# A change to a kernel

A Trainium2 kernel in raw Bass. Each change is traced through the code before it is run; then its result is given, and at the end why.

## The inputs

The reference program's inputs, by name, type and shape:

~~~text
x: float32 [100000, 128]
src: int32 [50000]
dst: int32 [50000]
edge_attr_16: float32 [50000, 16]
edge_weight: float32 [50000]
L0_gnn_Ws: float32 [3, 128, 128]
L0_gnn_bs: float32 [3, 128]
L0_gnn_gammas: float32 [3, 128]
L0_gnn_betas: float32 [3, 128]
L1_gnn_wpool1: float32 [128, 128]
L1_gnn_bpool1: float32 [128]
L1_gnn_wself1: float32 [128, 128]
L1_gnn_weve1: float32 [128, 128]
L1_gnn_wconv1: float32 [2]
L1_gnn_bconv1: float32 [1]
L1_gnn_bias1: float32 [128]
L1_gnn_wpool2: float32 [128, 128]
L1_gnn_bpool2: float32 [128]
L1_gnn_wself2: float32 [128, 128]
L1_gnn_weve2: float32 [128, 128]
L1_gnn_wconv2: float32 [2]
L1_gnn_bconv2: float32 [1]
L1_gnn_bias2: float32 [128]
L2_gnn_W1_l: float32 [128, 128]
L2_gnn_W1_r: float32 [128, 128]
L2_gnn_b1: float32 [128]
L2_gnn_W2_l: float32 [128, 128]
L2_gnn_W2_r: float32 [128, 128]
L2_gnn_b2: float32 [128]
L3_gnn_Wl: float32 [128, 128]
L3_gnn_bl: float32 [128]
L3_gnn_Wr: float32 [128, 128]
L3_gnn_br: float32 [128]
L3_gnn_We: float32 [16, 128]
L3_gnn_att: float32 [4, 32]
L3_gnn_bias: float32 [128]
L3_gnn_gamma: float32 [128]
L3_gnn_beta: float32 [128]
~~~

## The kernel

This version passes the check below. Parts that the changes do not touch are left out, as marked.

~~~python
from contextlib import ExitStack
import concourse.bass as bass
from concourse import mybir
F32 = mybir.dt.float32
I32 = mybir.dt.int32
U8 = mybir.dt.uint8
ALU = mybir.AluOpType
ACT = mybir.ActivationFunctionType
AX = mybir.AxisListType
P = 128
D = 128
T = 8
H = 4
CH = P * T
HALF = CH // 2
BN_EPS = 1e-5
# ... lines 17 to 22 stand in the diff
    def __init__(self, n_nodes, n_edges):
        self.n, self.e = n_nodes, n_edges
        self.node_chunks = -(-n_nodes // CH)
        self.edge_chunks = -(-n_edges // CH)
        self.edge_tiles = self.edge_chunks * T
        self.edges_padded = self.edge_chunks * CH
        self.node_pairs, self.edge_pairs = self.node_chunks // 2, self.edge_chunks // 2
        assert self.node_chunks % 2 == 0 and self.edge_chunks % 2 == 1 and self.edge_pairs > 2
        self.last_nodes = n_nodes - (self.node_chunks - 1) * CH
        assert self.last_nodes % T == 0 and n_nodes < FAR
        self.last_rows = self.last_nodes // T
    def rows(self, c):
        return self.last_rows if isinstance(c, int) and c == self.node_chunks - 1 else P
def used_before(c, lag):
    return not isinstance(c, int) or c >= lag
# ... lines 38 to 45 left out
def node_rows(t, c, sh):
    if isinstance(c, int) and c == sh.node_chunks - 1:
        part = t[0:sh.last_nodes, :]
    elif isinstance(c, int):
        part = t[sh.n - CH * (c + 1):sh.n - CH * c, :]
    else:
        part = t[bass.ds((sh.n - CH) - c * CH, CH), :]
    return part.rearrange("(p j) f -> p j f", j=T)
# ... lines 54 to 63 left out
    def sb(self, name, shape, dt=F32):
        return self.stack.enter_context(self.nc.sbuf_tensor(f"{self.name}_{name}", shape, dt))
# ... lines 66 to 73 left out
def spread_slots(ap, shape):
    return ap.unsqueeze(1).to_broadcast(shape)
def spread_features(ap, shape):
    return ap.unsqueeze(2).to_broadcast(shape)
# ... lines 78 to 92 left out
def load_constants(nc, a, k):
# ... lines 94 to 106 left out
    rows = {"gcn_b0": a["L0_gnn_bs"][0], "gcn_b1": a["L0_gnn_bs"][1], "gcn_b2": a["L0_gnn_bs"][2],
            "eve_b1": a["L1_gnn_bias1"], "eve_b2": a["L1_gnn_bias2"], "eve_r1": a["L1_gnn_bias1"], "eve_r2": a["L1_gnn_bias2"],
            "sage_b1": a["L2_gnn_b1"], "sage_b2": a["L2_gnn_b2"],
            "gat_b": a["L3_gnn_bias"], "blb_row": a["L3_gnn_bl"], "gat_gamma": a["L3_gnn_gamma"], "gat_beta": a["L3_gnn_beta"]}
    heads, width = a["L3_gnn_att"].shape
    with Phase(nc, "const") as ph:
# ... lines 113 to 134 left out
        with nc.Block() as block:
# ... lines 136 to 156 left out
            def _(pe):
                pe.wait_ge(loaded, 16 * len(loads))
                pe.wait_ge(ident_made, 1)
                for i, n in enumerate(turned):
# ... lines 161 to 169 left out
            def _(dve):
                for i, n in enumerate(turned):
# ... lines 172 to 208 left out
def index_tables(nc, a, k, dram, sh):
# ... lines 210 to 212 left out
    with Phase(nc, "index") as ph:
# ... lines 214 to 222 left out
        zero = ph.sb("zero", [P, sh.node_chunks * T])
# ... lines 224 to 227 left out
        filled = ph.sem("filled")
# ... lines 229 to 242 left out
        with nc.Block() as block:
            @block.gpsimd
            def _(pool):
                pool.memset(ints["src"][:, :, :], 0).then_inc(filled, 1)
                pool.memset(ints["dst"][:, :, :], FAR).then_inc(filled, 1)
                pool.memset(ints["prev"][:, :, :], -1).then_inc(filled, 1)
                pool.memset(flts["ew"][:, :, :], 0.0).then_inc(filled, 1)
                pool.memset(k["first_dst"][:, :], -1).then_inc(filled, 1)
                pool.memset(zero[:, :], 0.0).then_inc(filled, 1)
                pool.memset(no_run[:, :], 0).then_inc(filled, 1)
                pool.memset(k["edge_idx"][:, sh.edge_chunks, :, :], 0).then_inc(filled, 1)
                pool.memset(k["ready"][:, :], sh.n - 1).then_inc(filled, 1)
                pool.memset(k["dst_idx"][:, sh.edge_tiles:], 0).then_inc(filled, 1)
# ... lines 256 to 258 left out
            def _(sp):
                sp.wait_ge(filled, 10)
# ... lines 261 to 268 left out
                sp.dma_start(dram["degree"].rearrange("(p c) o -> p (c o)", p=P), zero[:, :]).then_inc(zeroed, 16)
                whole = (groups - 1) * P * P
                for i, (rows, out) in enumerate(((dst_rows, dp[1:1 + sh.edges_padded]), (ew_rows, dram["edge_ew"]),
# ... lines 272 to 278 left out
                sp.dma_start(k["ready"][0:1, 2:2 + firsts].unsqueeze(2), each, allow_slow_non_contiguous=True).then_inc(firsts_in, 16)
# ... lines 280 to 282 left out
            def _(dve):
# ... lines 284 to 294 left out
                for i, n in enumerate(order):
# ... lines 296 to 319 left out
            def _(pe):
                def turn_rows(i):
# ... lines 322 to 325 left out
                    for g, r in enumerate(rows_of):
# ... lines 327 to 329 left out
                for i, n in enumerate(order):
                    if i >= 2:
                        pe.wait_ge(in_sb, i - 1)
                    for g, r in enumerate(rows_of):
# ... lines 334 to 343 left out
def tiles_of(h):
    return range(H * h, H * h + H)
# ... lines 346 to 396 left out
class GatNodes:
    def __init__(self, ph, k, dram, sh, table, out):
        self.ph, self.k, self.sums_dram, self.sh, self.table, self.out = ph, k, dram["sums_gat"], sh, table, out
# ... lines 400 to 412 left out
    def load(self, sp, m, scattered):
        ph, sh = self.ph, self.sh
        for b in range(2):
            c = m * 2 + b
            sp.wait_ge(self.z1_done[b], m + 1)
            sp.sem_inc(ph.gate, 1)
            sp.wait_ge(self.xb_done[b], m + 1)
            sp.sem_inc(ph.gate, 1)
            sp.dma_start(self.x[b][0:sh.rows(c), :, :], node_rows(self.table, c, sh)).then_inc(self.x_in[b], 16)
        for s, n in enumerate(scattered):
            if not isinstance(n, int) or n > 0:
                sp.wait_ge(ph.scattered[s], 16 * T * n)
                sp.sem_inc(ph.gate, 1)
        for b in range(2):
            c = m * 2 + b
            sp.dma_start(self.sums[b][0:sh.rows(c), :, :], node_rows(self.sums_dram, c, sh)).then_inc(self.sums_in[b], 16)
# ... lines 429 to 433 left out
    def norm1(self, act, m, b, between=None):
        n = self.sh.rows(m * 2 + b)
        act.wait_ge(self.ln1[b].ready, m + 1)
        self.ln1[b].apply(act, self.z2[b], self.z1[b], n, 0, H)
        if between:
            between.take_root(act, m, self.k["ln_eps"])
        self.ln1[b].apply(act, self.z2[b], self.z1[b], n, H, T).then_inc(self.normed[b], 1)
    def norm2(self, act, m, b, n, between=None):
        act.wait_ge(self.ln2[b].ready, m + 1)
        act.wait_ge(self.stored[b], 16 * m + 16)
        self.ln2[b].apply(act, self.o[b], self.z2[b], n, 0, H)
        if between:
            between.take_root(act, m, self.k["ln_eps"])
        self.ln2[b].apply(act, self.o[b], self.z2[b], n, H, T).then_inc(self.out_ready[b], 1)
    def store(self, act, m, b):
        c = m * 2 + b
        act.dma_start(node_rows(self.out, c, self.sh), self.o[b][0:self.sh.rows(c), :, :]).then_inc(self.stored[b], 16)
    def store_before(self, act, m):
        act.wait_ge(self.out_ready[1], m + 1)
        act.sem_inc(self.ph.gate, 1)
        if isinstance(m, int):
# ... lines 455 to 460 left out
    def scalar(self, act, m, scattered):
# ... lines 462 to 490 left out
    def add_beta(self, dve, m, b):
        n = self.sh.rows(m * 2 + b)
        dve.tensor_tensor(self.xb[b][0:n, :, :], self.x[b][0:n, :, :], spread_slots(self.k["gat_beta"][0:n, :], [n, T, D]),
                          ALU.add).then_inc(self.xb_done[b], 1)
    def mult_gamma(self, dve, m, b):
        n = self.sh.rows(m * 2 + b)
        dve.wait_ge(self.normed[b], m + 1)
        dve.tensor_tensor(self.z2[b][0:n, :, :], self.z2[b][0:n, :, :], spread_slots(self.k["gat_gamma"][0:n, :], [n, T, D]),
# ... lines 499 to 504 left out
    def vector(self, dve, m, scattered):
# ... lines 506 to 547 left out
class Norm:
    def __init__(self, ph, name, slots, newton=False, copies=1):
# ... lines 550 to 552 left out
        self.root = ph.sb(f"{name}_root", [P, slots])
# ... lines 554 to 586 left out
    def solve_scale(self, dve, turn, copy=0):
        base, t, scale = turn * self.steps, self.tmp, self.scale[copy]
        if not self.newton:
            dve.wait_ge(self.rooted, turn + 1)
            dve.reciprocal(scale[:, :], self.root[:, :]).then_inc(self.step, 1)
# ... lines 592 to 594 left out
    def take_root(self, act, turn, eps):
        act.wait_ge(self.var_ready, turn + 1)
        act.activation(self.root[:, :], self.tmp[:, 1, :], ACT.Sqrt, bias=eps[:, 0:1], scale=1.0 / D).then_inc(self.rooted, 1)
# ... lines 598 to 603 left out
class NodePhase(Phase):
    def __init__(self, nc, name, sh, streams, out):
        super().__init__(nc, name)
        self.sh, self.streams, self.out_dram = sh, streams, out
    def __enter__(self):
# ... lines 609 to 611 left out
        self.gate = self.sem("gate")
        self.out_ready = self.sem("out_ready")
        return self
    def load_program(self, sp, free):
        def step(c, b, q):
            n = self.sh.rows(c)
            for name, src in self.streams.items():
                if used_before(c, 2):
                    for sem, per in free[name]:
                        sp.wait_ge(sem, per * (c - 1))
                        sp.sem_inc(self.gate, 1)
                sp.dma_start(self.buf[name][b][0:n, :, :], node_rows(src, c, self.sh)).then_inc(self.landed[name][b], 16)
        self.node_sweep(sp, step)
    def node_sweep(self, eng, step):
        sweep(eng, self.sh.node_chunks, self.sh.node_chunks - 1, step)
    def have(self, eng, name, b, q):
        eng.wait_ge(self.landed[name][b], 16 * q + 16)
def norm_nodes(nc, k, dram, sh, name, table, x0, out, scale_row, shift_row):
    pairs = sh.node_pairs
    with NodePhase(nc, name, sh, {"y": table, "x0": x0}, out) as ph:
# ... lines 632 to 647 left out
        with nc.Block() as block:
# ... lines 649 to 652 left out
            def _(pool):
                def step(c, b, q):
# ... lines 655 to 657 left out
                    pool.tensor_tensor(x, x, spread_slots(shift_row[0:n, :], [n, T, D]), ALU.add).then_inc(shifted, 1)
                ph.node_sweep(pool, step)
            @block.vector
            def _(dve):
                def unit(m, par):
                    for c, b, i, n in chunks(m, par):
                        ph.have(dve, "y", b, m)
                        if not isinstance(m, int) or m >= 2:
                            dve.wait_ge(ph.out_ready, c - 3)
                        dve.tensor_tensor(z[i][0:n, :, :], ph.buf["y"][b][0:n, :, :], spread_slots(scale_row[0:n, :], [n, T, D]),
# ... lines 668 to 678 left out
            def _(act):
                def unit(m, par):
                    ln.take_root(act, m, k["ln_eps"])
                    act.wait_ge(ln.ready, m + 1)
                    for c, b, i, n in chunks(m, par):
                        if not isinstance(m, int) or m >= 2:
                            act.wait_ge(stored[i], (m - par) * 8)
                        ln.apply(act, o[i], z[i], n, b * T, copy=par).then_inc(ph.out_ready, 1)
                    for c, b, i, n in chunks(m, par):
                        act.wait_ge(ph.out_ready, c + 1)
                        act.dma_start(node_rows(out, c, sh), o[i][0:n, :, :]).then_inc(stored[i], 16)
# ... lines 690 to 692 left out
def merged_sweep(eng, k, sh, edge_unit, node_unit, first_behind=2):
    full, last = sh.edge_pairs, sh.node_pairs - 1
    def ready(j):
        at = slice(j, j + 1) if isinstance(j, int) else bass.ds(j, 1)
        return eng.value_load(k["ready"][0:1, at], min_val=0, max_val=last)
    def nodes(first, end, scattered):
        with eng.If(first < end):
            with eng.Fori(first, end) as m:
                node_unit(m, scattered)
# ... lines 702 to 705 left out
    def unit(par, q):
        j = 2 * q + par
        edge_unit(j, par, q, 4, 4 if not isinstance(j, int) or j else 0)
# ... lines 709 to 729 left out
class Conv(Phase):
    def __init__(self, nc, name, k, dram, sh, table, sums, out, streams, turn_banks, out_banks, fill=None, wide=D):
        super().__init__(nc, name)
        self.fill_table, self.fill_row = fill if fill else (None, None)
        self.wide = wide
        self.k, self.dram, self.sh, self.table, self.out_dram, self.streams = k, dram, sh, table, out, streams
        self.node_sums, self.turn_banks, self.out_banks = sums, turn_banks, out_banks
    def __enter__(self):
        super().__enter__()
        self.rows = [self.sb(f"rows{b}", [P, T, self.wide]) for b in range(4)]
# ... lines 740 to 742 left out
        self.gate = self.sem("gate")
        self.slots = self.sem("slots")
        self.gathered = [self.sem(f"gathered{b}") for b in range(4)]
        self.scattered = [self.sem(f"scattered{b}") for b in range(4)]
# ... lines 747 to 761 left out
        self.filled = self.sem("filled")
# ... lines 763 to 769 left out
    def pool_program(self, pool):
        sh, k = self.sh, self.k
        nodes_end = pool.to_reg(sh.n - 1)
        def copy_indices(c, s):
            pool.tensor_copy(self.idx[s][:, :], k["edge_idx"][:, bass.ds(c, 1), :, :].rearrange("p o a t -> p (o a t)")).then_inc(self.slots, 1)
        def gather(c, s):
            b = s % 4
            if used_before(c, 4):
                pool.wait_ge(self.e_turned, 2 * c - 6)
                pool.sem_inc(self.gate, 1)
                if self.wide > D:
                    pool.wait_ge(self.src_taken, c - 3)
                    pool.sem_inc(self.gate, 1)
            pool.wait_ge(self.slots, c + 1)
            pool.sem_inc(self.gate, 1)
            for t in range(T):
                pool.indirect_dma_start(self.rows[b][:, t, :], None, self.table[:, :],
                                        bass.IndirectOffsetOnAxis(self.idx[s][:, t:t + 1], 0)).then_inc(self.gathered[b], 16)
        def scatter(c, s):
            b = s % 4
            pool.wait_ge(self.e_out_read, 2 * c + 2)
            pool.sem_inc(self.gate, 1)
            for t in range(T):
                pool.indirect_dma_start(self.node_sums[:, :], bass.IndirectOffsetOnAxis(self.idx[s][:, T + t:T + t + 1], 0),
                                        self.result[b][:, t, :], None, bounds_check=nodes_end,
                                        oob_is_err=False).then_inc(self.scattered[b], 16)
        def step(q, s):
            c = 8 * q + s
            if not isinstance(c, int) or c + 2 < sh.edge_chunks:
                if used_before(c, 6):
                    pool.wait_ge(self.scattered[(s + 2) % 4], (2 * q + ((s - 6) // 4 + 1)) * (16 * T))
                    pool.sem_inc(self.gate, 1)
# ... lines 802 to 817 left out
        for b in range(4):
            pool.wait_ge(self.scattered[b], 16 * T * ((sh.edge_chunks + 3 - b) // 4))
    def turn_half(self, pe, j, par, q, i, free):
# ... lines 821 to 825 left out
        for n in range(H):
            mm = pe.transpose(bank[:, n * P:(n + 1) * P], self.rows[b][:, H * (i % 2) + n, 0:D], self.k["ident"][:, :])
        mm.then_inc(self.e_turned, 1)
    def multiply_half(self, pe, j, i, lhs, weight):
# ... lines 830 to 832 left out
        for n in range(H):
            mm = pe.matmul(bank[:, n * D:(n + 1) * D], lhs[:, n * P:(n + 1) * P], weight[:, :], start=True, stop=True)
        mm.then_inc(self.e_multiplied, 1)
    def result_half(self, par, i):
        return self.result[2 * par + i // 2][:, H * (i % 2):H * (i % 2) + H, :]
    def edge_out(self, i):
        return self.e_out[i % self.out_banks][:, :].rearrange("p (t f) -> p t f", f=D)
    def result_free(self, eng, par, q, i):
        if i % 2 == 0 and (not isinstance(q, int) or q >= 1):
            eng.wait_ge(self.scattered[2 * par + i // 2], 16 * T * q)
    def load_nodes(self, sp, m, scattered):
        for name in sorted(self.streams, key=lambda name: name == "sums"):
            for b in range(2):
                c = m * 2 + b
                if name == "y":
                    sp.wait_ge(self.nodes_turned, 2 * m + b + 1)
                    sp.sem_inc(self.gate, 1)
                if name in self.used:
                    sp.wait_ge(self.used[name], 2 * m + b + 1)
                    sp.sem_inc(self.gate, 1)
                if name == "sums" and b == 0:
                    for s, n in enumerate(scattered):
                        if not isinstance(n, int) or n > 0:
                            sp.wait_ge(self.scattered[s], 16 * T * n)
                            sp.sem_inc(self.gate, 1)
                sp.dma_start(self.buf[name][b][0:self.sh.rows(c), :, :],
                             node_rows(self.streams[name], c, self.sh)).then_inc(self.landed[name][b], 16)
        if self.fill_table is not None:
            for b in range(2):
                c = m * 2 + b
                n = self.sh.rows(c)
                sp.dma_start(node_rows(self.fill_table, c, self.sh),
                             spread_slots(self.fill_row[0:n, :], [n, T, D])).then_inc(self.filled, 16)
    def all_filled(self, sp):
        if self.fill_table is not None:
            sp.wait_ge(self.filled, 16 * self.sh.node_chunks)
    def have(self, eng, name, m, b):
        eng.wait_ge(self.landed[name][b], 16 * m + 16)
    def turn_nodes(self, pe, m):
        for i in range(4):
# ... lines 873 to 876 left out
            for t in range(H):
                mm = pe.transpose(self.n_turn[i % 2][:, t * P:t * P + n], self.buf["y"][i // 2][0:n, H * (i % 2) + t, :],
                                  self.k["ident"][0:n, 0:n])
            mm.then_inc(self.n_turned, 1)
    def multiply_nodes(self, pe, m, weight, between=None):
        for i in range(4):
# ... lines 883 to 887 left out
            for t in range(H):
# ... lines 889 to 910 left out
    def store_before(self, act, m, out):
        act.wait_ge(self.finished, 2 * m + 2)
        act.sem_inc(self.gate, 1)
        if isinstance(m, int):
# ... lines 915 to 921 left out
    def store_pair(self, act, m, out):
        for b in range(2):
            c = m * 2 + b
            act.dma_start(node_rows(self.out_dram, c, self.sh), out[b][0:self.sh.rows(c), :, 0:D]).then_inc(self.stored[b], 16)
# ... lines 926 to 932 left out
def scan_start(eng, done, states, g, i):
    if isinstance(g, int) and g == 0:
# ... lines 935 to 937 left out
class GcnEdges:
    def __init__(self, ph, weight, bias, scale_shift):
        self.ph, self.weight, self.bias, self.scale_shift = ph, weight, bias, scale_shift
# ... lines 941 to 956 left out
    def sync(self, sp, j, par, q, halves, back):
        for b in range(halves // 2):
            if not isinstance(j, int) or j >= 1:
                sp.wait_ge(self.weighted, 4 * j + 2 * b - 2)
                sp.sem_inc(self.ph.gate, 1)
            sp.dma_start(self.w_all[b][:, :], self.weights[bass.ds(j * (2 * CH) + b * CH, CH)].partition_broadcast(P)).then_inc(self.w_in[b], 16)
# ... lines 963 to 977 left out
    def take_src_dinv(self, act, j, par, q, halves):
        for b in range(halves // 2):
            act.wait_ge(self.ph.gathered[2 * par + b], 16 * T * q + 16 * T)
            act.activation(self.src_dinv[:, bass.ds(j * (2 * T) + b * T, T)], self.ph.rows[2 * par + b][:, :, D], ACT.Copy).then_inc(self.ph.src_taken, 1)
# ... lines 982 to 999 left out
        ph, ss = self.ph, self.scale_shift
# ... lines 1001 to 1010 left out
        ph, g = self.ph, 4 * j + i
# ... lines 1012 to 1022 left out
    def vector(self, dve, j, par, q, halves, back):
        ph = self.ph
# ... lines 1025 to 1027 left out
        if back:
            wait_from(dve, ph.e_out_read, 4 * j - 4)
            dve.tensor_copy(self.scales[:, 0:back * H], ph.k["dinv_slot"][:, bass.ds((j - 1) * (2 * T), back * H)]).then_inc(self.scales_set, 1)
        for i in range(4):
# ... lines 1032 to 1038 left out
            if i < halves:
                dve.wait_ge(self.weighted, g + 1)
                start = scan_start(dve, self.summed, self.sums, g, i)
                dve.tensor_tensor_scan(self.sums[:, i, :], ph.k["same_run"][:, bass.ds(j * (4 * HALF) + i * HALF, HALF)],
# ... lines 1043 to 1045 left out
def result_of_tiles(dve, ph, par, q, i, scales, bias):
    par, q = before(par, q)
    ph.result_free(dve, par, q, i)
    for t in range(H):
        ins = dve.scalar_tensor_tensor(out=ph.result_half(par, i)[:, t, :], in0=ph.edge_out(i)[:, t, :],
                                       scalar=scales[:, i * H + t:i * H + t + 1], in1=bias[:, :], op0=ALU.mult, op1=ALU.add)
    ins.then_inc(ph.e_out_read, 1)
class EveEdges:
    def __init__(self, ph, no):
        k = ph.k
        self.ph = ph
# ... lines 1057 to 1069 left out
        ph = self.ph
# ... lines 1071 to 1095 left out
    def scalar(self, act, j, par, q, halves, back):
        ph = self.ph
# ... lines 1098 to 1110 left out
        def begin(i):
            g = 4 * j + i
            wait_from(act, self.lo_done, g - 1)
            act.sem_inc(ph.gate, 1)
            act.activation(self.begin[:, i % 2, :], ph.k["same_run"][:, bass.ds(j * (4 * HALF) + i * HALF, HALF)], ACT.Copy,
# ... lines 1116 to 1128 left out
    def vector(self, dve, j, par, q, halves, back):
        ph = self.ph
        def result(jj, p, n, i):
            dve.wait_ge(ph.e_multiplied, 4 * jj + i + 1)
            ph.result_free(dve, p, n, i)
            dve.tensor_tensor(ph.result_half(p, i), ph.edge_out(i), spread_slots(self.bias[:, :], [P, H, D]), ALU.add).then_inc(ph.e_out_read, 1)
# ... lines 1135 to 1139 left out
        def scans(i):
# ... lines 1141 to 1144 left out
            dve.tensor_tensor_scan(self.hi[:, i % 2, :], ph.k["same_run"][:, bass.ds(j * (4 * HALF) + i * HALF, HALF)], self.pT[:, i % 2, :],
# ... lines 1146 to 1167 left out
class SageEdges:
    def __init__(self, ph, weight, bias):
        self.ph, self.weight, self.bias = ph, weight, bias
# ... lines 1171 to 1186 left out
    def vector(self, dve, j, par, q, halves, back):
        ph = self.ph
        if back:
            wait_from(dve, ph.e_out_read, 4 * j - 4)
            dve.tensor_copy(self.scales[:, 0:back * H], ph.k["inv_count"][:, bass.ds((j - 1) * (2 * T), back * H)]).then_inc(self.scales_set, 1)
        for i in range(4):
# ... lines 1193 to 1197 left out
            if i < halves:
                dve.wait_ge(ph.e_turned, g + 1)
                start = scan_start(dve, self.summed, self.sums, g, i)
                dve.tensor_tensor_scan(self.sums[:, i, :], ph.k["same_run"][:, bass.ds(j * (4 * HALF) + i * HALF, HALF)],
                                       ph.e_turn[i % ph.turn_banks][:, :], start, ALU.mult, ALU.add).then_inc(self.summed, 1)
class GcnNodes:
    def __init__(self, ph, no, scale_shift, next_scale_shift, as_rows):
        self.ph, self.no, self.scale_shift, self.next_ss, self.as_rows = ph, no, scale_shift, next_scale_shift, as_rows
# ... lines 1206 to 1226 left out
    def tensor(self, pe, m, scattered):
        ph = self.ph
# ... lines 1229 to 1237 left out
    def tensor_end(self, pe):
        last = self.ph.sh.node_chunks - 2
# ... lines 1240 to 1245 left out
    def scalar(self, act, m, scattered):
        ph = self.ph
# ... lines 1248 to 1250 left out
        ph = self.ph
# ... lines 1252 to 1260 left out
    def vector(self, dve, m, scattered):
        ph, k = self.ph, self.ph.k
        dve.wait_ge(ph.n_out_read, 4 * m + 2)
        for b in range(2):
            n = ph.sh.rows(m * 2 + b)
            column = bass.ds((ph.sh.node_chunks - 1) - m * 2 - b, 1)
# ... lines 1267 to 1271 left out
        for i in range(4):
# ... lines 1273 to 1280 left out
            for t in range(H):
                tt = H * (i % 2) + t
# ... lines 1283 to 1293 left out
    def vector_end(self, dve):
        ph, k, sh = self.ph, self.ph.k, self.ph.sh
        gamma, beta = k[f"gamma{self.no}"], k[f"beta{self.no}"]
        mean, sq, var, m2, root = (self.small[:, i:i + 1] for i in range(5))
        ss, step, gram = self.next_ss, self.bn_step, self.gram
        dve.wait_ge(self.gram_done, sh.node_chunks + 3)
# ... lines 1300 to 1309 left out
        rsqrt(dve, root, var, sq, self.root_step, 0)
        dve.tensor_tensor(ss[:, 0:1], root, gamma[:, :], ALU.mult).then_inc(step, 1)
# ... lines 1312 to 1316 left out
        if self.last:
# ... lines 1318 to 1321 left out
            dve.wait_ge(self.gram_done, sh.node_chunks + 5)
# ... lines 1323 to 1325 left out
class LinearNodes:
    def __init__(self, ph, weight, finish):
        self.ph, self.weight, self.finish = ph, weight, finish
# ... lines 1329 to 1337 left out
    def tensor(self, pe, m, scattered):
# ... lines 1339 to 1349 left out
    def vector(self, dve, m, scattered):
        ph = self.ph
# ... lines 1352 to 1361 left out
        for i in range(4):
            b = i // 2
            n = ph.sh.rows(m * 2 + b)
            half = slice(H * (i % 2), H * (i % 2) + H)
# ... lines 1366 to 1396 left out
    def scalar(self, act, m, scattered):
# ... lines 1398 to 1400 left out
        ph = self.ph
# ... lines 1402 to 1415 left out
    k, sh = ph.k, ph.sh
# ... lines 1417 to 1442 left out
def gcn_conv(nc, k, dram, sh, name, no, table, x0, out, scale_shift, next_scale_shift, as_rows=None, fill=None):
# ... lines 1444 to 1448 left out
    with Conv(nc, name, k, dram, sh, gathered, sums, out, streams, turn_banks=2, out_banks=1, fill=fill, wide=wide) as ph:
        run_conv(nc, ph, GcnEdges(ph, k[f"gcn{no}"], k[f"gcn_b{no}"], scale_shift),
                 GcnNodes(ph, no, scale_shift, next_scale_shift, as_rows))
def eve_conv(nc, k, dram, sh, name, no, table, out, finish, x0=None, fill=None):
    sums = dram["sums_eve%d" % no]
    streams = {"y": table, "sums": sums} | ({"x0": x0} if x0 is not None else {})
    with Conv(nc, name, k, dram, sh, table, sums, out, streams, turn_banks=1, out_banks=1, fill=fill) as ph:
        run_conv(nc, ph, EveEdges(ph, no), LinearNodes(ph, k[f"self{no}"], finish))
def sage_conv(nc, k, dram, sh, name, no, table, out, finish, x0=None, fill=None):
    sums = dram["sums_sage%d" % no]
    streams = {"y": table, "sums": sums} | ({"x0": x0} if x0 is not None else {})
    with Conv(nc, name, k, dram, sh, table, sums, out, streams, turn_banks=2, out_banks=2, fill=fill) as ph:
        run_conv(nc, ph, SageEdges(ph, k[f"sage_l{no}"], k[f"sage_b{no}"]), LinearNodes(ph, k[f"sage_r{no}"], finish))
class Degrees(Phase):
    def __init__(self, nc, k, dram, sh, x, out, fill):
        super().__init__(nc, "deg")
        self.k, self.dram, self.sh, self.x_dram, self.out_dram = k, dram, sh, x, out
        self.fill_table, self.fill_row = fill
    def __enter__(self):
        super().__enter__()
        tiles = self.sh.edge_tiles
        self.pairs = [self.sb(f"pairs{b}", [2, 2 * CH]) for b in range(2)]
        self.sums = [self.sb(f"sums{b}", [2, CH]) for b in range(2)]
        self.both_tab = self.sb("both_tab", [P, tiles, 2])
        self.e_lift, self.e_pos, self.e_root, self.e_inv = (self.sb(n, [P, tiles]) for n in ("e_lift", "e_pos", "e_root", "e_inv"))
        self.deg_slot = [self.sb(f"deg_slot{b}", [P, T]) for b in range(4)]
        self.place_slot = [self.sb(f"place_slot{b}", [P, T], I32) for b in range(8)]
        self.sums_bank = [self.ps(f"sums_bank{b}", [P, T, 2]) for b in range(2)]
        self.x = [self.sb(f"x{b}", [P, T, D]) for b in range(2)]
        self.xs = [self.sb(f"xs{b}", [P, T, WIDE]) for b in range(2)]
        self.deg, self.lift, self.pos, self.root, self.inv, self.dinv = (
            self.sb(n, [P, 2, T]) for n in ("deg", "lift", "pos", "root", "inv", "dinv"))
        self.gate = self.sem("gate")
        self.constants_set = self.sem("constants_set")
        self.mask_in, self.ew_in = self.pair("mask_in"), self.pair("ew_in")
        self.summed, self.turned = self.sem("summed"), self.sem("turned")
        self.deg_ready, self.counts_ready, self.place_set = self.sem("deg_ready"), self.sem("counts_ready"), self.sem("place_set")
        self.scattered = [self.sem(f"scattered{b}") for b in range(4)]
        self.e_lifted, self.e_rooted, self.e_step = self.sem("e_lifted"), self.sem("e_rooted"), self.sem("e_step")
        self.x_in, self.deg_in, self.stored = self.pair("x_in"), self.pair("deg_in"), self.pair("stored")
        self.deg_read, self.lifted, self.rooted = self.sem("deg_read"), self.sem("lifted"), self.sem("rooted")
        self.inverted, self.dinv_ready = self.sem("inverted"), self.sem("dinv_ready")
        self.low_scaled, self.high_scaled = self.pair("low_scaled"), self.pair("high_scaled")
        self.filled = self.sem("filled")
        return self
    def grant(self, pool):
        pool.sem_inc(self.deg_read, 1)
        for b in range(2):
            pool.sem_inc(self.low_scaled[b], 1)
            pool.sem_inc(self.high_scaled[b], 1)
            pool.sem_inc(self.stored[b], 16)
    def pool_program(self, pool):
        sh, k = self.sh, self.k
        nodes_end = pool.to_reg(sh.n - 1)
        def copy_places(c, s):
            pool.tensor_copy(self.place_slot[s][:, :], k["edge_idx"][:, bass.ds(c, 1), 1, :].rearrange("p o t -> p (o t)")).then_inc(self.place_set, 1)
        def step(q, s):
            c, b = 8 * q + s, s % 4
            if not isinstance(c, int) or c + 2 < sh.edge_chunks:
                if used_before(c, 6):
                    pool.wait_ge(self.scattered[(s + 2) % 4], (2 * q + ((s - 6) // 4 + 1)) * (16 * T))
                    pool.sem_inc(self.gate, 1)
                copy_places(c + 2, (s + 2) % 8)
            pool.wait_ge(self.place_set, c + 1)
            pool.sem_inc(self.gate, 1)
            pool.wait_ge(self.deg_ready, c + 1)
            pool.sem_inc(self.gate, 1)
            for t in range(T):
                pool.indirect_dma_start(self.dram["degree"][:, :], bass.IndirectOffsetOnAxis(self.place_slot[s][:, t:t + 1], 0),
                                        self.deg_slot[b][:, t:t + 1], None, bounds_check=nodes_end,
                                        oob_is_err=False).then_inc(self.scattered[b], 16)
# ... lines 1520 to 1529 left out
        for b in range(4):
            pool.wait_ge(self.scattered[b], 16 * T * ((sh.edge_chunks + 3 - b) // 4))
    def sync(self, sp, j, par, q, halves, back):
        n = halves * HALF
        if n == 0:
            return
        if used_before(j, 2):
            sp.wait_ge(self.summed, 2 * j - 2)
            sp.sem_inc(self.gate, 1)
        sp.dma_start(self.k["same_run"][:, bass.ds(j * (2 * CH), n)],
                     self.dram["run_mask"][bass.ds(j * (2 * CH), n)].partition_broadcast(P)).then_inc(self.mask_in[par], 16)
# ... lines 1541 to 1546 stand in the diff
            sp.sem_inc(self.gate, 1)
# ... lines 1548 to 1566 stand in the diff
            pe.wait_ge(self.summed, c + 1)
            pe.sem_inc(self.gate, 1)
            if used_before(c, 2):
                pe.wait_ge(self.counts_ready, c - 1)
                pe.sem_inc(self.gate, 1)
            for t in range(T):
                mm = pe.transpose(self.sums_bank[i][:, t, :], self.sums[i][:, t * P:(t + 1) * P], self.k["ident"][0:2, 0:2])
            mm.then_inc(self.turned, 1)
    def scan(self, dve, j, par, q, i):
# ... lines 1576 to 1584 left out
        dve.tensor_tensor_scan(self.sums[i][:, :], self.k["same_run"][0:2, bass.ds(c * CH, CH)],
                               self.pairs[par][:, i * CH:(i + 1) * CH], start, ALU.mult, ALU.add).then_inc(self.summed, 1)
    def take_sums(self, dve, j, par, q, i):
        c, slot = 2 * j + i, 2 * par + i
        dve.wait_ge(self.turned, c + 1)
        if not isinstance(q, int) or q >= 1:
            dve.wait_ge(self.scattered[slot], 16 * T * q)
        dve.tensor_copy(self.deg_slot[slot][:, :], self.sums_bank[i][:, :, 0]).then_inc(self.deg_ready, 1)
        dve.tensor_copy(self.both_tab[:, bass.ds(c * T, T), :], self.sums_bank[i][:, :, :]).then_inc(self.counts_ready, 1)
    def vector_start(self, dve):
        for b in range(2):
            dve.memset(self.pairs[b][:, :], 1.0).then_inc(self.constants_set, 1)
        for b in range(2):
            dve.memset(self.xs[b][:, :, :], 0.0).then_inc(self.constants_set, 1)
    def vector(self, dve, j, par, q, halves, back):
        for i in range(2):
            if i < back // 2:
                self.take_sums(dve, j - 1, *before(par, q), i)
            if i < halves // 2:
                self.scan(dve, j, par, q, i)
        if halves == 0:
            self.edge_factors(dve)
    def edge_factors(self, dve):
        k, deg = self.k, self.both_tab[:, :, 0]
        dve.wait_ge(self.counts_ready, self.sh.edge_chunks)
        dve.tensor_scalar(self.e_lift[:, :], deg, 1.0, 1e-12, ALU.add, ALU.max).then_inc(self.e_lifted, 1)
        dve.tensor_scalar(self.e_pos[:, :], deg, 1.0, 0.0, ALU.add, ALU.is_gt).then_inc(self.e_step, 1)
# ... lines 1612 to 1618 left out
            act.wait_ge(self.e_lifted, 1)
            act.activation(self.e_root[:, :], self.e_lift[:, :], ACT.Sqrt).then_inc(self.e_rooted, 1)
    def node_scalar(self, act, m, scattered):
        sh = self.sh
        act.wait_ge(self.lifted, m + 1)
        act.activation(self.root[:, :, :], self.lift[:, :, :], ACT.Sqrt).then_inc(self.rooted, 1)
        act.wait_ge(self.dinv_ready, m + 1)
        for b in range(2):
# ... lines 1627 to 1633 stand in the diff
            c = m * 2 + b
            act.wait_ge(self.low_scaled[b], m + 2)
            act.sem_inc(self.gate, 1)
# ... lines 1637 to 1642 stand in the diff
            dve.wait_ge(self.deg_in[b], 16 * m + 16)
        dve.tensor_scalar(self.lift[:, :, :], self.deg[:, :, :], 1.0, 1e-12, ALU.add, ALU.max).then_inc(self.lifted, 1)
        dve.tensor_scalar(self.pos[:, :, :], self.deg[:, :, :], 1.0, 0.0, ALU.add, ALU.is_gt).then_inc(self.deg_read, 1)
        dve.wait_ge(self.rooted, m + 1)
        dve.reciprocal(self.inv[:, :, :], self.root[:, :, :]).then_inc(self.inverted, 1)
        for b in range(2):
            dve.wait_ge(self.low_scaled[b], m + 1)
        dve.wait_ge(self.inverted, m + 1)
        dve.wait_ge(self.deg_read, m + 2)
        dve.tensor_tensor(self.dinv[:, :, :], self.inv[:, :, :], self.pos[:, :, :], ALU.mult).then_inc(self.dinv_ready, 1)
        dve.wait_ge(self.dinv_ready, m + 1)
        for b in range(2):
            n = sh.rows(m * 2 + b)
# ... lines 1656 to 1663 stand in the diff
def degrees(nc, k, dram, sh, x, out, fill):
    with Degrees(nc, k, dram, sh, x, out, fill) as ph:
        with nc.Block() as block:
            @block.gpsimd
            def _(pool):
                ph.grant(pool)
                ph.pool_program(pool)
            @block.sync
# ... lines 1672 to 1678 stand in the diff
            @block.scalar
            def _(act):
                act.wait_ge(ph.constants_set, 4)
# ... lines 1682 to 1687 stand in the diff
                dve.wait_ge(ph.constants_set, 4)
                merged_sweep(dve, k, sh, lambda *u: ph.vector(dve, *u), lambda *u: ph.node_vector(dve, *u), first_behind=3)
                dve.wait_ge(ph.e_step, 4)
class GatConv(Phase):
    def __init__(self, nc, name, a, k, dram, sh, table):
        super().__init__(nc, name)
        self.k, self.sh, self.table, self.attr_dram = k, sh, table, a["edge_attr_16"]
        self.node_sums = dram["sums_gat"]
        self.heads, self.width = a["L3_gnn_att"].shape
        self.n_attr = self.attr_dram.shape[1]
        self.real = sh.e - (sh.edge_chunks - 1) * CH
    def __enter__(self):
# ... lines 1700 to 1712 left out
        self.inv_den = [self.sb(f"inv_den{i}", [P, H, self.heads]) for i in range(2)]
# ... lines 1714 to 1717 left out
        self.gate, self.slots = self.sem("gate"), self.sem("slots")
        self.gathered = [self.sem(f"gathered{b}") for b in range(4)]
        self.scattered = [self.sem(f"scattered{b}") for b in range(4)]
# ... lines 1721 to 1734 left out
    def den_part(self, s):
        return self.small_ps[:, s * H * self.heads:(s + 1) * H * self.heads]
    def pool_program(self, pool):
        sh, k = self.sh, self.k
        nodes_end = pool.to_reg(sh.n - 1)
        dst_idx = k["dst_idx"][:, :].rearrange("p (c t) -> p c t", t=T)
        def copy_indices(c, s):
            pool.tensor_copy(self.idx[s][:, 0:2 * T], k["edge_idx"][:, bass.ds(c, 1), :, :].rearrange("p o a t -> p (o a t)")).then_inc(self.slots, 1)
            pool.tensor_copy(self.idx[s][:, 2 * T:3 * T], dst_idx[:, bass.ds(c, 1), :].rearrange("p o t -> p (o t)")).then_inc(self.slots, 1)
        def gather(c, s):
            b = s % 4
            if used_before(c, 4):
                pool.wait_ge(self.turned, 2 * c - 6)
                pool.sem_inc(self.gate, 1)
            pool.wait_ge(self.slots, 2 * c + 2)
            pool.sem_inc(self.gate, 1)
            for t in range(T):
                for rows, at in ((self.src_rows, t), (self.dst_rows, 2 * T + t)):
                    pool.indirect_dma_start(rows[b][:, t, :], None, self.table[:, :],
                                            bass.IndirectOffsetOnAxis(self.idx[s][:, at:at + 1], 0)).then_inc(self.gathered[b], 16)
        def scatter(c, s):
            b = s % 4
            pool.wait_ge(self.result_ready, 2 * c + 2)
            pool.sem_inc(self.gate, 1)
            for t in range(T):
                pool.indirect_dma_start(self.node_sums[:, :], bass.IndirectOffsetOnAxis(self.idx[s][:, T + t:T + t + 1], 0),
                                        self.result[b][:, t, :], None, bounds_check=nodes_end,
                                        oob_is_err=False).then_inc(self.scattered[b], 16)
        def step(q, s):
            c = 8 * q + s
            if not isinstance(c, int) or c + 2 < sh.edge_chunks:
                if used_before(c, 6):
                    pool.wait_ge(self.scattered[(s + 2) % 4], (2 * q + ((s - 6) // 4 + 1)) * (16 * T))
                    pool.sem_inc(self.gate, 1)
# ... lines 1769 to 1784 left out
        for b in range(4):
            pool.wait_ge(self.scattered[b], 16 * T * ((sh.edge_chunks + 3 - b) // 4))
    def sync(self, sp, j, par, q, halves, back):
        sh, ea = self.sh, self.attr_dram
        for b in range(halves // 2):
            c = 2 * j + b
            if not isinstance(j, int) or j >= 1:
                sp.wait_ge(self.turned, 4 * j + 2 * b - 2)
                sp.sem_inc(self.gate, 1)
            if isinstance(c, int) and c == sh.edge_chunks - 1:
# ... lines 1795 to 1797 left out
            else:
                part = ea[bass.ds((sh.e - CH) - c * CH, CH), :]
                sp.dma_start(self.attr[b][:, :, :], part.rearrange("(t p) d -> p t d", p=P)).then_inc(self.attr_in[b], 16)
    def tensor(self, pe, j, par, q, halves, back):
        k = self.k
        def turn(i):
# ... lines 1804 to 1807 left out
            if i % 2 == 0:
                last = isinstance(j, int) and 2 * j + i // 2 == self.sh.edge_chunks - 1
# ... lines 1810 to 1812 left out
            for n, t in enumerate(tiles_of(i % 2)):
# ... lines 1814 to 1820 left out
        def project(i):
# ... lines 1822 to 1829 left out
            for n, t in enumerate(tiles_of(i % 2)):
                mm = pe.matmul(self.pre_ps[:, n * P:(n + 1) * P], k["gat_e"][:, T - 1 - t, :], self.attrT[i // 2][:, :],
                               start=False, stop=n == H - 1)
# ... lines 1833 to 1840 left out
        def value(i):
# ... lines 1842 to 1846 left out
            pe.matmul(self.val_ps[:, :].rearrange("p (t e) -> p t e", e=P), k["blb_row"][0:1, :],
                      spread_slots(k["ones"][0:1, :], [1, H, P]), start=False, stop=True).then_inc(self.val_mm, 1)
        def turn_back(i):
# ... lines 1850 to 1854 left out
            for n in range(H):
# ... lines 1856 to 1858 left out
            for n in range(H):
# ... lines 1860 to 1881 left out
    def scalar(self, act, j, par, q, halves, back):
# ... lines 1883 to 1902 left out
        def begin(i):
# ... lines 1904 to 1907 left out
            act.sem_inc(self.gate, 1)
            act.activation(self.begin[i % 2][:, :], k["same_run"][:, bass.ds((j - 1) * (2 * CH) + i * HALF, HALF)], ACT.Copy,
# ... lines 1910 to 1935 left out
    def vector(self, dve, j, par, q, halves, back):
# ... lines 1937 to 1964 left out
        def sums(i):
# ... lines 1966 to 1968 left out
            go_on = (lambda z: 0.0 if isinstance(g, int) and g == 0 else z[1 - s][:, HALF - 1:HALF])
# ... lines 1970 to 1981 left out
        def divide(i):
# ... lines 1983 to 1987 left out
            inv = self.inv_den[s]
            dve.wait_ge(self.out_turned, g + 1)
            wait_from(dve, self.result_ready, g - 1)
            dve.tensor_scalar(inv[:, :, :].rearrange("p t a -> p (t a)"), self.den_part(s), 1e-16, None, ALU.add).then_inc(self.guarded, 1)
            dve.wait_ge(self.guarded, 2 * g + 1)
            dve.reciprocal(inv[:, :, :], inv[:, :, :]).then_inc(self.guarded, 1)
            dve.wait_ge(self.guarded, 2 * g + 2)
            if i % 2 == 0 and (not isinstance(n, int) or n >= 1):
                dve.wait_ge(self.scattered[slot], 16 * T * n)
            dve.tensor_tensor(self.result[slot][:, H * (i % 2):H * (i % 2) + H, :].rearrange("p t (a w) -> p (t a) w", w=self.width),
                              self.out_ps[:, :].rearrange("p (t w) -> p t w", w=self.width),
                              spread_features(inv[:, :, :].rearrange("p t a -> p (t a)"), [P, H * self.heads, self.width]),
# ... lines 2000 to 2040 left out
def build(nc, a, out):
    sh = Shapes(a["x"].shape[0], a["src"].shape[0])
    nodes_padded = sh.node_chunks * CH
# ... lines 2044 to 2047 left out
    dram = {f"sums_{n}": scratch(f"sums_{n}", [sh.n, D]).ap() for n in bias_of} | {
            "degree": scratch("degree", [nodes_padded, 1]).ap(),
# ... lines 2050 to 2055 left out
    with ExitStack() as ctx:
# ... lines 2057 to 2081 left out
        keep("dinv_sq", [P, sh.node_chunks, T], stack=early)
# ... lines 2083 to 2114 left out
~~~

## The check

Each version is built for the chip and then run in the instruction-level simulator with its race detector on. The run must end, and the outputs must be finite and agree with the reference within bounds. A version can fail by a data race, a semaphore race, a deadlock, NaN or inf, wrong values, a read of memory that it has not written, or a refusal by the build. The simulator fills memory that was never written with NaN and refuses most reads of bytes that still belong to an earlier tile. The race detector takes semaphore waits and drains, with what follows from them, as order. Queue order serves between TensorE's matmuls and transposes, except in the row-tile case below; on another engine it does not order a compute instruction's write after an earlier compute instruction's read, whatever the distance. It also counts as data races, when nothing orders them, two engines on one PSUM bank and 32-partition quadrant, reads included; two matmuls from different row tiles of one tiling mode into one bank and quadrant; and two Pool instructions in which different Q7 cores both read or both write the same 16 partitions, the cores being counted from each operand's start partition. A wait on an engine's compute instruction covers its earlier compute instructions. Most reads of SBUF or PSUM bytes last written under another tensor's name are refused, padding included.

## Change 1, to the kernel above

~~~diff
--- before.py
+++ after.py
@@ -17,6 +17,7 @@
 LN_EPS = 1e-5
 BIG = 3.0e38
 FAR = 1 << 20
+LOW = 2
 PACE = 2
 WIDE = D + 4
 class Shapes:
@@ -1541,6 +1542,15 @@
         sp.dma_start(self.pairs[par][0:1, 0:n], self.dram["edge_ew"][bass.ds(j * (2 * CH), n)].partition_broadcast(1)).then_inc(self.ew_in[par], 16)
     def load(self, sp, m, scattered):
         sh = self.sh
+        for s, n in enumerate(scattered):
+            if not isinstance(n, int) or n > 0:
+                sp.wait_ge(self.scattered[s], 16 * T * n)
+                sp.sem_inc(self.gate, 1)
+        sp.wait_ge(self.deg_read, m + 1)
+        sp.sem_inc(self.gate, 1)
+        for b in range(2):
+            c = m * 2 + b
+            sp.dma_start(self.deg[0:sh.rows(c), b, :].unsqueeze(2), node_rows(self.dram["degree"], c, sh)).then_inc(self.deg_in[b], 16)
         for b in range(2):
             c = m * 2 + b
             sp.wait_ge(self.low_scaled[b], m + 1)
@@ -1548,19 +1558,6 @@
             sp.wait_ge(self.high_scaled[b], m + 1)
             sp.sem_inc(self.gate, 1)
             sp.dma_start(self.x[b][0:sh.rows(c), :, :], node_rows(self.x_dram, c, sh)).then_inc(self.x_in[b], 16)
-        for s, n in enumerate(scattered):
-            if not isinstance(n, int) or n > 0:
-                sp.wait_ge(self.scattered[s], 16 * T * n)
-                sp.sem_inc(self.gate, 1)
-        sp.wait_ge(self.deg_read, m + 1)
-        sp.sem_inc(self.gate, 1)
-        for b in range(2):
-            c = m * 2 + b
-            sp.dma_start(self.deg[0:sh.rows(c), b, :].unsqueeze(2), node_rows(self.dram["degree"], c, sh)).then_inc(self.deg_in[b], 16)
-        for b in range(2):
-            c = m * 2 + b
-            n = sh.rows(c)
-            sp.dma_start(node_rows(self.fill_table, c, sh), spread_slots(self.fill_row[0:n, :], [n, T, D])).then_inc(self.filled, 16)
     def tensor(self, pe, j, par, q, halves, back):
         for i in range(halves // 2):
             c = 2 * j + i
@@ -1627,7 +1624,7 @@
             n = sh.rows(m * 2 + b)
             act.wait_ge(self.x_in[b], 16 * m + 16)
             act.wait_ge(self.stored[b], 16 * m + 16)
-            for t in range(H):
+            for t in range(LOW):
                 ins = act.activation(self.xs[b][0:n, t, 0:D], self.x[b][0:n, t, :], ACT.Copy, scale=self.dinv[0:n, b, t:t + 1])
             ins.then_inc(self.low_scaled[b], 1)
         for b in range(2):
@@ -1637,6 +1634,10 @@
             act.wait_ge(self.high_scaled[b], m + 2)
             act.sem_inc(self.gate, 1)
             act.dma_start(node_rows(self.out_dram, c, sh), self.xs[b][0:sh.rows(c), :, :]).then_inc(self.stored[b], 16)
+        for b in range(2):
+            c = m * 2 + b
+            n = sh.rows(c)
+            act.dma_start(node_rows(self.fill_table, c, sh), spread_slots(self.fill_row[0:n, :], [n, T, D])).then_inc(self.filled, 16)
     def node_vector(self, dve, m, scattered):
         sh, k = self.sh, self.k
         for b in range(2):
@@ -1656,8 +1657,8 @@
             dve.wait_ge(self.x_in[b], 16 * m + 16)
             dve.wait_ge(self.stored[b], 16 * m + 16)
             dve.tensor_copy(self.xs[b][0:n, :, D], self.dinv[0:n, b, :])
-            dve.tensor_tensor(self.xs[b][0:n, H:T, 0:D], self.x[b][0:n, H:T, :],
-                              spread_features(self.dinv[0:n, b, H:T], [n, H, D]), ALU.mult).then_inc(self.high_scaled[b], 1)
+            dve.tensor_tensor(self.xs[b][0:n, LOW:T, 0:D], self.x[b][0:n, LOW:T, :],
+                              spread_features(self.dinv[0:n, b, LOW:T], [n, T - LOW, D]), ALU.mult).then_inc(self.high_scaled[b], 1)
         for b in range(2):
             column = bass.ds((sh.node_chunks - 1) - m * 2 - b, 1)
             dve.tensor_tensor(k["dinv_sq"][:, column, :].rearrange("p o t -> p (o t)"), self.dinv[:, b, :], self.dinv[:, b, :], ALU.mult)
@@ -1672,7 +1673,6 @@
             def _(sp):
                 sp.wait_ge(ph.constants_set, 4)
                 merged_sweep(sp, k, sh, lambda *u: ph.sync(sp, *u), lambda *u: ph.load(sp, *u), first_behind=3)
-                sp.wait_ge(ph.filled, 16 * sh.node_chunks)
             @block.tensor
             def _(pe):
                 merged_sweep(pe, k, sh, lambda *u: ph.tensor(pe, *u), None)
@@ -1682,6 +1682,7 @@
                 merged_sweep(act, k, sh, lambda *u: ph.scalar(act, *u), lambda *u: ph.node_scalar(act, *u), first_behind=3)
                 for b in range(2):
                     act.wait_ge(ph.stored[b], 16 * sh.node_pairs + 16)
+                act.wait_ge(ph.filled, 16 * sh.node_chunks)
             @block.vector
             def _(dve):
                 ph.vector_start(dve)
~~~

### Trace

1. Hunks in order.
- Constant `LOW = 2` added.
- `load`: the waits on `scattered` and `deg_read` and the `deg` DMAs now precede the `x` DMAs; the fill DMAs leave SP.
- `node_scalar`: slots 0..LOW-1 instead of 0..H-1 of `xs[b]`, signalling `low_scaled[b]`.
- `node_scalar`: fill DMAs issued from Activation after the stores, on `filled`.
- `node_vector`: slots LOW..T-1 of `xs[b]`, factor shape `[n, T - LOW, D]`, signalling `high_scaled[b]`.
- SP's final wait on `filled` is removed; Activation gains it.

2. Name `LOW`: is it already used? The printed code shows no other module-level `LOW`; methods read it at call time. `T - LOW` = 6, and `self.dinv[0:n, b, 2:8]` is `[n, 6]`, spread to `[n, 6, 128]`. Input `x[b][0:n, 2:8, :]` and output `xs[b][0:n, 2:8, 0:128]` have the same shape. The shapes agree.

3. Coverage of `xs`: Activation writes slots 0 and 1, columns 0:128; Vector writes 2..7, columns 0:128, plus column D for all eight. The union is all slots with no overlap. Columns D+1..D+3 come from the memset, covered by `constants_set` 4 on Activation and Vector. Values remain x times dinv.

4. Write-after-read on `x[b]`: `low_scaled[b]` is granted 1, so trip 0 waits for 1, trip 1 for 2, reached after trip 0's two activations. `high_scaled[b]` behaves alike after the Vector multiply. Each signal is on the last reader of its part, and those waits still stand directly before the `x` DMA, for both b.

5. `deg` reuse: the DMA in trip m waits `deg_read >= m + 1`. Grant 1, then trip 0's `pos` instruction makes 2. The `lift` read precedes `pos` on Vector, and a wait on an engine's compute instruction covers its earlier compute instructions. Trip 1 waits 2: safe. Do the moved DMAs lose an order formerly got from `low_scaled`/`high_scaled`? The only other reader named is `lift`/`pos`, both covered.

6. Semaphore `deg_in[b]`: trip m+1's increment may now occur before Vector waits 16m+16 again? Trip 1's DMA needs `deg_read` 2, signalled by `pos`, which stands after both `deg_in` waits of trip 0. So the consumer has passed its wait before the next increment. `deg_in[b]` trip 0's DMA and trip 1's DMA are ordered through that wait as well.

7. `x_in[b]`: two waiters, Activation and Vector, at 16m+16. The next DMA waits for both scaled semaphores, each incremented after the respective wait. This is unchanged.

8. Could the new order deadlock? Loading deg(m) needs `deg_read` m+1, produced by Vector's `pos` of m-1, needing deg(m-1) and free `lift`/`pos` buffers; no printed link requires x(m). Scatter waits need Pool, which needs `deg_ready` from edge takes on Vector. Vector reaches edge unit work after node trips whose loads are issued earlier by SP. Previously x(m) went before the scatter wait and fill after; now x(m) follows the wait. Vector's x need for trip m comes after deg(m), which already needed the same scatters. No cycle arises.

9. Does `lift` have write-after-read protection? Activation reads `lift` for `rooted` m+1; Vector waits it before going on. The `dinv` write waits `low_scaled[b] >= m + 1`, which covers Activation's readers of slots 0:2 in trip m-1. The Vector readers of `dinv` include the 2:8 multiply and `dinv_sq`; is a write after them ordered? The multiply on trip m-1 signals `high_scaled`; SP waits it before x(m), but Vector's `dinv` write previously had which chain?

10. Vector's `deg_in` wait m used to follow SP's `high_scaled[b] >= m+1` wait, since deg DMAs came after x DMAs. So formerly deg_in(m) proved the multiply of m-1 done before the `dinv` write. Now deg_in(m) comes before that wait. Remaining waits before the `dinv` write: `rooted`, `low_scaled`, `inverted`, `deg_read >= m + 2`. `deg_read` m+2 is trip m's `pos`, an instruction later than trip m-1's multiply and `dinv_sq` on Vector; `inverted` m+1 is later still. A wait on an engine's compute instruction covers its earlier compute instructions, so these readers are ordered.

11. The same test for `pos` and `inv`: trip m `pos` overwrites what trip m-1's `dinv` product read. Trip m-1's `dve.wait_ge(self.dinv_ready, m + 1)` closes it on Vector. `inv` likewise. `root`, written by Activation in trip m after `lifted` m+1, was read by `reciprocal` of m-1, earlier on Vector: covered. `lift` in trip m, read by Activation in m-1: `rooted` wait closes.

12. `xs` reuse: trip m writes by both engines wait `stored[b] >= 16m + 16`, with grant 16. The store waits `low_scaled` m+2 and `high_scaled` m+2 before reading. Closed.

13. Fill from Activation: source `fill_row`, a broadcast in a plain DMA; same dtype, HWDGE permitted. Destination rows are disjoint per chunk. Was `fill_row` loaded earlier? SP read it in this same phase with no own wait, and the `const` phase precedes it. Fill count: two per trip, `node_pairs` trips, 16 each, total 16 * `node_chunks`; the final wait matches. No wait on intermediate `filled` values exists. Other users of `fill_table` in this phase are not printed; scatters go to `degree`. Activation's wait stands last in its section of the block, before the phase ends. Does any left-out line issue `filled` waits on SP? Not decidable.

14. `dinv_sq`: read of `dinv` after `dinv_ready`, unaffected. Activation's next-trip ops after fill DMAs touch no fill memory.

15. Weighing: no fault found. The riskiest new access is the `dinv` overwrite once deg loads no longer trail `high_scaled`; `dve.wait_ge(self.deg_read, m + 2)` closes it. The forecast is a pass.

Verdict before the run: it passes the check (chance of passing: 85 in 100).

### Result

The version passed the check. It also gave the right result on a Trainium2 chip.

## Why change 1 passed

A near version failed with a semaphore race:

~~~text
SemaphoreRace: SP (I-839) increments semaphore 120:deg_deg_in0 from 16 to 32 and is not ordered after DVE (I-2096)'s wait for it >= 16, which can be met by SP (I-839) (incremented it to 16) and also by this update: on hardware the wait may pass after either.
~~~

From that version to this one (the hunks that bear on the fault; 5 others are left out):

~~~diff
--- before.py
+++ after.py
@@ -1478,6 +1478,6 @@
         self.x = [self.sb(f"x{b}", [P, T, D]) for b in range(2)]
         self.xs = [self.sb(f"xs{b}", [P, T, WIDE]) for b in range(2)]
-        self.deg = self.sb("deg", [P, self.sh.node_chunks, T])
-        self.lift, self.pos, self.root, self.inv, self.dinv = (self.sb(n, [P, 2, T]) for n in ("lift", "pos", "root", "inv", "dinv"))
+        self.deg, self.lift, self.pos, self.root, self.inv, self.dinv = (
+            self.sb(n, [P, 2, T]) for n in ("deg", "lift", "pos", "root", "inv", "dinv"))
         self.gate = self.sem("gate")
         self.constants_set = self.sem("constants_set")
@@ -1547,8 +1547,9 @@
                 sp.wait_ge(self.scattered[s], 16 * T * n)
                 sp.sem_inc(self.gate, 1)
+        sp.wait_ge(self.deg_read, m + 1)
+        sp.sem_inc(self.gate, 1)
         for b in range(2):
             c = m * 2 + b
-            sp.dma_start(self.deg[0:sh.rows(c), bass.ds(c, 1), :].rearrange("p o t -> p (o t)").unsqueeze(2),
-                         node_rows(self.dram["degree"], c, sh)).then_inc(self.deg_in[b], 16)
+            sp.dma_start(self.deg[0:sh.rows(c), b, :].unsqueeze(2), node_rows(self.dram["degree"], c, sh)).then_inc(self.deg_in[b], 16)
         for b in range(2):
             c = m * 2 + b
~~~

The change moves the degree loads to the front of `load`, ahead of the waits on `low_scaled` and `high_scaled`. From then on `sp.wait_ge(self.deg_read, m + 1)`, which moves with them, has to hold each new load back. `grant` gives 1 and trip 0's `pos` instruction makes 2, so trip 1's loads wait for that `pos`. It stands on Vector after both `dve.wait_ge(self.deg_in[b], 16 * m + 16)`. Hence neither `deg_in[b]` nor the bytes of `deg` are reused too early.

The near version gives every chunk its own columns of `deg`, so no load overwrites unread values, and drops that wait from `load`. The semaphores `deg_in[b]` still serve every trip. Its `x` waits come after the degree loads of the same trip, and trip 0's are met by the grants. So SP can raise `deg_deg_in0` from 16 to 32 with nothing ordering this after Vector's wait for 16, as the message reports.

The deciding rule comes from the message: an increment that could also meet a wait must be ordered after that wait or after the increments that the wait counted. In the kernel before the change, the `deg_read` wait and the earlier `x` waits both stood before these loads.

The trace in hindsight. Step 6 decided it: it asks whether `deg_in[b]` can be raised again before Vector's wait and closes that with `deg_read` 2, which is exactly the line the near version lacks. Step 5 does the same for the bytes of `deg`. Step 15 named the `dinv` overwrite as the riskiest access, while the near run shows the semaphore reuse of step 6 to be the close one. Step 8 rested partly on left-out lines of `merged_sweep`, and step 13 left a possible SP wait on `filled` open; the pass and the chip result settle both for the inputs run.

To carry over. When DMA loads move ahead of other waits, or a private region per trip makes the buffer-reuse wait look needless, check that the completion semaphore reused every trip is still raised only after the consumer's previous wait or after the increments that this wait counted.
